# A change to a kernel

A Trainium2 kernel in raw Bass. Each change is traced through the code before it is run; then its result is given, and at the end why.

## The inputs

From the reference program:

~~~python
kernel_name = 'mk_gps_d1_gnn_r8_44b1e4'
~~~

The reference program's inputs, by name, type and shape:

~~~text
x: float32 [1250, 512]
src: int32 [40000]
dst: int32 [40000]
edge_attr_20: float32 [40000, 20]
edge_attr_3: float32 [40000, 3]
edge_weight: float32 [40000]
L0_gnn_W_in2f_s: float32 [128, 128]
L0_gnn_W_in2f_v: float32 [128, 128]
L0_gnn_Wf1: float32 [20, 128]
L0_gnn_bf1: float32 [128]
L0_gnn_Wf2: float32 [128, 768]
L0_gnn_bf2: float32 [768]
L0_gnn_W1_s: float32 [256, 128]
L0_gnn_W1_v: float32 [256, 128]
L0_gnn_W2_s: float32 [128, 128]
L0_gnn_W2_v: float32 [128, 128]
L0_mix_Wq: float32 [512, 512]
L0_mix_Wk: float32 [512, 512]
L0_mix_Wv: float32 [512, 512]
L0_mix_Wo: float32 [512, 512]
L0_mix_bo: float32 [512]
L0_ffn_Ins_tk: float32 [1, 16, 512]
L0_ffn_gate_w: float32 [512, 8]
L0_ffn_expert_w: float32 [8, 512, 512]
L0_ffn_expert_b: float32 [8, 512]
L0_ffn_gamma_w: float32 [8, 512]
L0_ffn_beta_w: float32 [8, 512, 512]
L0_ffn_rmod_w: float32 [512, 8]
~~~

## The kernel

This version passes the check below. Parts that the changes do not touch are left out, as marked.

~~~python
from contextlib import ExitStack
import numpy as np
import concourse.bass as bass
from concourse import mybir
F32 = mybir.dt.float32
F32R = mybir.dt.float32r
BF16 = mybir.dt.bfloat16
I32 = mybir.dt.int32
ALU = mybir.AluOpType
ACT = mybir.ActivationFunctionType
AX_X = mybir.AxisListType.X
ds = bass.ds
# ... lines 13 to 55 left out
def gps_layer(nc, x, src, dst, edge_attr_20, edge_attr_3, edge_weight, W_in2f_s, W_in2f_v, Wf1, bf1, Wf2, bf2,
# ... lines 57 to 62 left out
    NB = 10
# ... lines 64 to 97 left out
    with ctx:
# ... lines 99 to 104 left out
        PS = ctx.enter_context(nc.psum_tensor("PS", [P, 8, 512], F32))
# ... lines 106 to 472 left out
        sv_psum, s_abs, s_ln, s_ready = sem("mixed_psum"), sem("s_abs"), sem("s_log"), sem("s_ready")
# ... lines 474 to 878 left out
        def _(act):
# ... lines 880 to 1013 left out
                if 0 <= t < NB and r == 2:
                    exp_q(t)
                if 0 <= t < NB and r == 4:
                    exp_k(t)
                if exists(i, c + 3):
                    log_part(i, c + 3)
                if exists(i, c + 4):
                    radial(i, c + 4)
                if 0 <= t < NB and r == 4:
                    copy_qT(t)
            bias_rows()
            table_rows(NB - 1)
            radial(0, 0)
            stage_f(2)
            values(NB - 2)
            log_part(0, 0)
            radial(0, 1)
            high(0, 0)
            stage_f(3)
            values(NB - 1)
            log_part(0, 1)
            radial(0, 2)
            stage_f(4)
            radial(0, 3)
            log_part(0, 2)
            for m in range(STEPS):
                filters(m // RING, m % RING)
            def direction_products(q):
                act.wait_ge(g_ready, q + 1)
                for t in range(tiles_in(q)):
                    if q >= MBS:
                        act.wait_ge(summed, tiles(q - MBS) + min(t + 1, tiles_in(q - MBS)))
                    for k in range(3):
                        last = a.activation(message_slot(q)[:, t, k:k + 5:4, :], GB[q % GBS][:, t, 0:k + 3:k + 2, :],
                                            ACT.Copy, scale=record_slot(q)[:, t, 4 * C + k:4 * C + k + 1])
                    last.then_inc(pc_ready, 1)
            for q in range(GROUPS):
                direction_products(q)
            def evac_sums(t):
                act.wait_ge(aT_psum, t + 1)
                if t >= 2:
                    act.wait_ge(sv_psum, t - 1)
                for b in range(2):
                    last = a.activation(AT[:, t % 2, 4 * b:4 * b + 4, 0:NT],
                                        PS[:, 4 * (t % 2) + b, 0:4 * NT].rearrange("p (k n) -> p k n", n=NT), ACT.Copy)
                last.then_inc(aT_ready, 1)
            def ssp_part(t):
                h = t % 2
                act.wait_ge(sv_psum, t + 1)
                if t >= 2:
                    act.wait_ge(s_ready, t - 1)
                a.activation(sz[:, h, 0:NT], PS[:, 4 * h + 2, 0:NT], ACT.Abs).then_inc(s_abs, 1)
                act.wait_ge(s_abs, 2 * t + 1)
                a.activation(sz[:, h, 0:NT], sz[:, h, 0:NT], ACT.Exp, scale=-1.0).then_inc(s_abs, 1)
                act.wait_ge(s_abs, 2 * t + 2)
                a.activation(sz[:, h, 0:NT], sz[:, h, 0:NT], ACT.Ln, bias=half[:, 0:1], scale=0.5).then_inc(s_ln, 1)
            def inverse_std(t):
                act.wait_ge(var2_ready, t + 1)
                r, w, v = rstd[0:NT, t:t + 1], newton[0:NT, t:t + 1], var_eps[0:NT, t:t + 1]
                a.activation(r, v, ACT.Ln).then_inc(std2_step, 1)
                act.wait_ge(std2_step, 5 * t + 1)
                a.activation(r, r, ACT.Exp, scale=-0.5).then_inc(std2_step, 1)
                act.wait_ge(std2_step, 5 * t + 2)
                a.activation(w, r, ACT.Copy, scale=r).then_inc(std2_step, 1)
                act.wait_ge(std2_step, 5 * t + 3)
                a.activation(w, w, ACT.Copy, scale=v).then_inc(std2_step, 1)
                act.wait_ge(std2_step, 5 * t + 4)
                a.activation(w, w, ACT.Copy, scale=-0.5, bias=1.5).then_inc(std2_step, 1)
                act.wait_ge(std2_step, 5 * t + 5)
                a.activation(r, r, ACT.Copy, scale=w).then_inc(rstd2_ready, 1)
            def split_high(e):
                act.wait_ge(we_in[e][0], we_in[e][1] + 16)
                part = slice(e * KD * OUT, (e + 1) * KD * OUT)
                a.activation(we_high[:, part], WR[:, part], ACT.Copy).then_inc(we_split_h, 1)
            def copy_xT(t):
                act.wait_ge(xfT_psum, t + 1)
                if t >= 2:
                    act.wait_ge(logit_psum, t - 1)
                a.activation(xT[:, t % 2, :, :], PS[:, 7, 0:KD * NT].rearrange("p (k n) -> p k n", k=KD), ACT.Copy)\
                    .then_inc(xT_copied, 1)
# ... lines 1094 to 1108 stand in the diff
                act.wait_ge(xg_psum, n + 1)
                if n >= 2:
                    act.wait_ge(eo_psum, n - 1)
                a.activation(xs_high[:, n % 2, :, :].rearrange("p k n -> p (k n)"), PS[:, n % 2, :], ACT.Copy)\
                    .then_inc(xs_ready, 1)
            def slot_result(n):
                act.wait_ge(eo_psum, n + 1)
                if n >= YBS:
                    act.wait_ge(y_out[n % YBS][0], y_out[n % YBS][1] + 16 * (n // YBS))
                a.activation(YB[:, n % YBS, :], PS[:, 2 + n % 2, :], ACT.Copy).then_inc(yb_ready, 1)
            slot_columns(0)
            for n in range(SLOTS):
                if n + 1 < SLOTS:
                    slot_columns(n + 1)
                slot_result(n)
                if n == SHIFT_SLOT:
                    act.wait_ge(shift_ready, 1)
                    a.activation(prob[0:NT], prob[0:NT], ACT.Exp).then_inc(prob_exp, 1)
                if n == COMB_SLOT:
                    for q, (t0, m) in enumerate(quads):
                        act.wait_ge(combT_psum, q + 1)
                        a.activation(comb_t[0:X8, t0:t0 + m, :],
                                     PS[0:X8, 4 + q, 0:m * NT].rearrange("p (t n) -> p t n", t=m),
                                     ACT.Copy).then_inc(combT_ready, 1)
        @block.vector
        def _(dve):
            v = nc.vector
            steps = [0]
            def step(ins):
                steps[0] += 1
                ins.then_inc(dve_step, 1)
                dve.wait_ge(dve_step, steps[0])
            def statistics(ts, part):
                dve.wait_ge(x_in[part], 32)
                for t in ts:
                    last = v.bn_stats(stats[0:NT, t, :], X[0:NT, t, :])
                step(last)
                for t in ts:
                    last = v.bn_aggr(aggr[0:NT, t, :], stats[0:NT, t, :])
                step(last)
                cols = slice(ts[0], ts[-1] + 1)
                v.tensor_scalar(var_eps[0:NT, cols], aggr[0:NT, cols, 1], EPS, None, ALU.add).then_inc(var_ready, 1)
                step(v.tensor_copy(mean[0:NT, cols], aggr[0:NT, cols, 0]))
            def inverse_root(ts, part):
                cols = slice(ts[0], ts[-1] + 1)
                dve.wait_ge(std_ready, part + 1)
                step(v.reciprocal(rstd[0:NT, cols], rstd[0:NT, cols]))
            def normal(t):
                if t >= XNS:
                    dve.wait_ge(xT_psum, t - XNS + 1)
                v.tensor_scalar(XN[0:NT, t % XNS, :], X[0:NT, t, :], mean[0:NT, t:t + 1], rstd[0:NT, t:t + 1],
                                ALU.subtract if t < 2 else ALU.add, ALU.mult).then_inc(xn_ready, 1)
            v.memset(eps_col, EPS)
            step(v.memset(half[:, 0:1], 0.5))
            statistics(range(0, 2), 0)
            inverse_root(range(0, 2), 0)
            normal(0)
            normal(1)
            def receiving_blocks():
                step(v.tensor_copy(srcf, srci))
                step(v.memset(srcf[REM:P, FULL:RC1], 1e6))
                step(v.tensor_scalar(tA, srcf, -float((NT - 1) // 2), 1.0 / NT, ALU.add, ALU.mult))
                step(v.tensor_scalar(tB, tA, 1.5 * 2.0 ** 23, None, ALU.add))
                step(v.tensor_scalar(bkt, tB, -1.5 * 2.0 ** 23, None, ALU.add))
                v.scalar_tensor_tensor(meta[:, 0:RC1, 3], bkt, -float(NT), srcf, ALU.mult, ALU.add)
                step(v.memset(rnk, 0.0))
            def count_block(t):
                mask = block_mask[t]
                step(v.tensor_scalar(mask, bkt, float(t), None, ALU.is_equal))
                step(v.tensor_tensor_scan(tB, ones[:, 0:RC1], mask, 0.0, ALU.mult, ALU.add))
                v.tensor_copy(cnt[:, t:t + 1], tB[:, RC1 - 1:RC1]).then_inc(counts_ready, 1)
                step(v.tensor_tensor(tC, mask, tB, ALU.mult))
                step(v.tensor_tensor(rnk, rnk, tC, ALU.add))
            def block_bases():
                dve.wait_ge(counts_psum, 1)
                step(v.tensor_scalar(pref, PS[:, 7, 0:NB], -1.0, None, ALU.add))
                v.tensor_copy(tot, PS[:, 7, NB:2 * NB]).then_inc(counts_read, 1)
                dve.wait_ge(counts_read, 1)
                step(v.tensor_scalar(ints[:, 0:NB], tot, float(P - 1), None, ALU.add))
                step(v.tensor_scalar(ints[:, 0:NB], ints[:, 0:NB], P.bit_length() - 1, None, ALU.arith_shift_right))
# ... lines 1189 to 1483 left out
                v.tensor_tensor(p[:, :, 4, :], p[:, :, 4, :], p[:, :, 6, :], ALU.add).then_inc(dot_sum, 1)
            def message_d(q):
                n = tiles_in(q)
                vec = GB[q % GBS][:, 0:n, 2:5, :]
                v.tensor_tensor(vec, vec, record_slot(q)[:, :, 2 * C:3 * C].unsqueeze(2).to_broadcast([P, n, 3, C]),
                                ALU.mult).then_inc(d_ready, 1)
            def message_b(q):
                m = message_slot(q)
                dve.wait_ge(dot_sum, 2 * q + 2)
                if q >= MBS:
                    dve.wait_ge(summed, tiles(q - MBS + 1))
                v.tensor_tensor(m[:, :, 3, :], m[:, :, 4, :], record_slot(q)[:, :, 3 * C:4 * C], ALU.mult)\
                    .then_inc(b_ready, 1)
            def flush(r, q):
                c = table_entry(RUN[r])
                word = dve.value_load(goff[0:1, c:c + 1], min_val=0, max_val=(NB - 1) * MSG)
                dve.wait_ge(summed, tiles(q + 1))
                if r:
                    dve.wait_ge(flushed, r)
                dst_ap = acc[0:NT, ds(word, MSG)]
                b = 2 * (r % PSS)
                v.tensor_tensor(dst_ap, dst_ap, PS[0:NT, b:b + 2, :].rearrange("p b n -> p (b n)"), ALU.add)\
                    .then_inc(flushed, 1)
            def messages(q):
                dot_first(q)
                dot_second(q)
                message_d(q)
                message_b(q)
            mixing_weights()
            zero_sums(0)
            for n in range(NB):
                if n < 4:
                    zero_sums(2 * n + 1)
                    zero_sums(2 * n + 2)
                elif n == 4:
                    zero_sums(ZERO_PARTS - 1)
                add_mix(n)
                if n == 6:
                    for c in range(RING):
                        dve.wait_ge(scattered[c], landed(c))
                    dve.wait_ge(empty_scattered, 16 * (NCOL - LOOPED))
                    dve.wait_ge(acc_zero, ZERO_PARTS)
                    scalar_parts(0)
                    for t in range(TPQ):
                        onehot_of(0, t)
                elif n == 7:
                    scalar_parts(1)
                elif n == 8:
                    messages(0)
                    for t in range(TPQ):
                        onehot_of(1, t)
            scalar_parts(2)
            messages(1)
            for t in range(TPQ):
                onehot_of(2, t)
            assert not any(FLUSHED_IN[:3])
            for q in range(3, FLUSH_END):
                new, old = q < GROUPS, q <= GROUPS
                if new:
                    scalar_parts(q)
                    onehot_of(q, 0)
                if old:
                    dot_first(q - 1)
                if old:
                    dot_second(q - 1)
                if new:
                    onehot_of(q, 1)
                if old:
                    message_d(q - 1)
                if new:
                    onehot_of(q, 2)
                if old:
                    message_b(q - 1)
                if new:
                    onehot_of(q, 3)
                for r in FLUSHED_IN[q]:
                    flush(r, LAST_GROUP[r])
            def activate(t):
                dve.wait_ge(s_ln, t + 1)
                if t >= 2:
# ... lines 1564 to 1573 stand in the diff
                step(v.bn_stats(stats[0:NT, t, :], X[0:NT, t, :]))
                step(v.bn_aggr(aggr[0:NT, t, :], stats[0:NT, t, :]))
                v.tensor_scalar(var_eps[0:NT, t:t + 1], aggr[0:NT, t, 1:2], EPS, None, ALU.add).then_inc(var2_ready, 1)
            def normal2(t):
                dve.wait_ge(rstd2_ready, t + 1)
                v.tensor_scalar(XF[0:NT, t, 0:D], X[0:NT, t, :], aggr[0:NT, t, 0:1], rstd[0:NT, t:t + 1], ALU.subtract,
                                ALU.mult).then_inc(xf_ready, 1)
            def read_logits(t):
                dve.wait_ge(logit_psum, t + 1)
                v.scalar_tensor_tensor(raw_logits[0:NT, :], gate_sum[0:NT, :], aggr[0:NT, t, 0:1],
                                       PS[0:NT, logit_bank, logit_at:logit_at + X8], ALU.mult, ALU.add)\
                    .then_inc(logit_read, 1)
                dve.wait_ge(logit_read, t + 1)
                step(v.scalar_tensor_tensor(lg[0:NT, t, :], raw_logits[0:NT, :], rstd[0:NT, t:t + 1], rgam[0:NT, :],
                                            ALU.mult, ALU.add))
            def choose(b):
                t0, n = batches[b]
                ts = slice(t0, t0 + n)
                mine = lg[0:NT, ts, :].unsqueeze(3).to_broadcast([NT, n, X8, X8])
                others = lg[0:NT, ts, :].unsqueeze(2).to_broadcast([NT, n, X8, X8])
                more, same = cmp_a[0:NT, 0:n], cmp_b[0:NT, 0:n]
                v.tensor_tensor(more, others, mine, ALU.is_gt)
                step(v.tensor_tensor(same, others, mine, ALU.is_equal))
                step(v.tensor_tensor(same, same, tie[0:NT].unsqueeze(1).to_broadcast([NT, n, X8, X8]), ALU.mult))
                step(v.tensor_tensor(more, more, same, ALU.add))
                step(v.reduce_sum(rank[0:NT, ts, :], more, AX_X))
                step(v.tensor_scalar(sel[0:NT, ts, :], rank[0:NT, ts, :], 2.0, None, ALU.is_lt))
                if b == 0:
                    dve.wait_ge(tables, 1)
                for t in range(t0, t0 + n):
                    last = v.tensor_tensor(cum[0:NT, t + 1, :], cum[0:NT, t, :], sel[0:NT, t, :], ALU.add)
                    if t + 1 < t0 + n:
                        step(last)
                last.then_inc(sel_ready, 1)
                for k in range(2):
                    last = v.tensor_scalar(pick[0:NT, k, ts, :], rank[0:NT, ts, :], float(1 - k), None, ALU.is_equal)
                step(last)
                step(v.tensor_tensor(picked[0:NT, 1, ts, :], pick[0:NT, 1, ts, :],
                                     own0[0:NT, :].unsqueeze(1).to_broadcast([NT, n, X8]), ALU.mult))
                step(v.reduce_sum(XF[0:NT, ts, D + 1], picked[0:NT, 1, ts, :], AX_X))
            def rows_of(dest, ts, n):
                both = picked[0:NT, :, ts, :]
                step(v.tensor_tensor(both, pick[0:NT, :, ts, :],
                                     place[0:NT, ts, :].unsqueeze(1).to_broadcast([NT, 2, n, X8]), ALU.mult))
                step(v.reduce_sum(rowf[0:NT, :, ts], both, AX_X))
                return v.tensor_copy(dest[0:NT, :, ts], rowf[0:NT, :, ts])
            def places(b):
                t0, n = batches[b]
                ts = slice(t0, t0 + n)
                dve.wait_ge(place_psum, b + 1)
                step(v.tensor_tensor(place[0:NT, ts, :],
                                     PS[0:NT, place_bank[b], 0:n * X8].rearrange("p (t e) -> p t e", t=n),
                                     region0[0:NT, :].unsqueeze(1).to_broadcast([NT, n, X8]), ALU.add))
                rows_of(xrow, ts, n).then_inc(rows_ready, 1)
            def slot_tables():
                dve.wait_ge(total_psum, 1)
                step(v.tensor_copy(etot, PS[:, total_bank, 0:X8]))
                step(v.tensor_scalar(ints[:, 0:X8], etot, float(P - 1), None, ALU.add))
                step(v.tensor_scalar(ints[:, 0:X8], ints[:, 0:X8], P.bit_length() - 1, None, ALU.arith_shift_right))
                step(v.tensor_copy(eslot, ints[:, 0:X8]))
                step(v.tensor_scalar(eslot, eslot, 1.0, -1.0, ALU.max, ALU.add))
                v.scalar_tensor_tensor(elast, etot, -1.0, region0, ALU.add, ALU.add)
                flags = listed.rearrange("p (j e) -> p j e", e=X8)
                step(v.tensor_tensor(flags, eslot.unsqueeze(1).to_broadcast([P, ROUNDS, X8]),
                                     round_no.unsqueeze(2).to_broadcast([P, ROUNDS, X8]), ALU.is_ge))
                step(v.tensor_tensor_scan(places_to, ones[:, 0:LISTED], listed, 0.0, ALU.mult, ALU.add))
                step(v.tensor_tensor(slot_after, slot_no.unsqueeze(2).to_broadcast([P, MORE, LISTED]),
                                     places_to.unsqueeze(1).to_broadcast([P, MORE, LISTED]), ALU.is_ge))
                step(v.reduce_sum(slot_place, slot_after, AX_X))
                step(v.tensor_scalar(slot_round, slot_place, 1.0 / X8, -(X8 - 1.0) / (2.0 * X8), ALU.mult, ALU.add))
                step(v.tensor_scalar(slot_round, slot_round, 1.5 * 2.0 ** 23, None, ALU.add))
                step(v.tensor_scalar(slot_round, slot_round, -1.5 * 2.0 ** 23, None, ALU.add))
                v.scalar_tensor_tensor(slot_pos, slot_round, float(P), slot_pos, ALU.mult, ALU.add)
                step(v.scalar_tensor_tensor(slot_e, slot_round, -float(X8), slot_place, ALU.mult, ALU.add))
                v.tensor_scalar(slot_word, slot_e, float(KD * OUT), None, ALU.mult)
                v.tensor_scalar(slot_own, slot_e, float(P), None, ALU.mult)
                step(v.tensor_scalar(slot_e, slot_e, float(REGION), None, ALU.mult))
                v.tensor_tensor(slot_a, slot_pos, slot_e, ALU.add)
                step(v.tensor_tensor(slot_cmp, slot_e.unsqueeze(2).to_broadcast([P, MORE, X8]),
                                     region0.unsqueeze(1).to_broadcast([P, MORE, X8]), ALU.is_equal))
                step(v.tensor_tensor(slot_x, slot_cmp, elast.unsqueeze(1).to_broadcast([P, MORE, X8]), ALU.mult))
                step(v.reduce_sum(slot_b, slot_x, AX_X))
                v.tensor_tensor(slot_blank, slot_blank, slot_a, ALU.subtract)
                step(v.tensor_tensor(slot_b, slot_a, slot_b, ALU.is_gt))
                step(v.tensor_tensor(slot_blank, slot_blank, slot_b, ALU.mult))
                v.tensor_tensor(slot_row, slot_a, slot_blank, ALU.add).then_inc(slots_ready, 1)
            def shifted_logits():
                step(v.reduce_max(st1[0:NT, :], lg[0:NT], AX_X))
                v.tensor_tensor(prob[0:NT], lg[0:NT], st1[0:NT, :].unsqueeze(2).to_broadcast([NT, NB, X8]), ALU.subtract)\
                    .then_inc(shift_ready, 1)
            def mixture():
                over_e = st1[0:NT, :].unsqueeze(2).to_broadcast([NT, NB, X8])
                dve.wait_ge(prob_exp, 1)
                step(v.reduce_sum(st1[0:NT, :], prob[0:NT], AX_X))
                step(v.reciprocal(st1[0:NT, :], st1[0:NT, :]))
                step(v.tensor_tensor(prob[0:NT], prob[0:NT], over_e, ALU.mult))
                v.tensor_tensor(comb[0:NT], prob[0:NT], sel[0:NT], ALU.mult).then_inc(comb_ready, 1)
                step(v.tensor_tensor(prob[0:NT], prob[0:NT], gam8[0:NT, :].unsqueeze(1).to_broadcast([NT, NB, X8]),
                                     ALU.mult))
                step(v.tensor_tensor(picked[0:NT], pick[0:NT],
                                     prob[0:NT].unsqueeze(1).to_broadcast([NT, 2, NB, X8]), ALU.mult))
                step(v.reduce_sum(cgk[0:NT], picked[0:NT], AX_X))
            def split_low(e):
                dve.wait_ge(we_split_h, e + 1)
                part = slice(e * KD * OUT, (e + 1) * KD * OUT)
                v.tensor_tensor(we_low[:, part], WR[:, part], we_high[:, part].bitcast(F32), ALU.subtract)\
                    .then_inc(we_split_l, 1)
            def slot_low(n):
                dve.wait_ge(xs_ready, n + 1)
                if n >= 2:
                    dve.wait_ge(eo_psum, n - 1)
                v.tensor_tensor(xs_low[:, n % 2, :, :].rearrange("p k n -> p (k n)"), PS[:, n % 2, :],
                                xs_high[:, n % 2, :, :].rearrange("p k n -> p (k n)").bitcast(F32), ALU.subtract)\
                    .then_inc(xl_ready, 1)
            def slot_tokens(n):
                own = float(P * n) if n < X8 else slot_own[:, n - X8:n - X8 + 1]
                dve.wait_ge(*slot_in(n))
                v.scalar_tensor_tensor(token_row[:, n:n + 1], XG[:, n % XGS, D + 1:D + 2], own, XG[:, n % XGS, D:D + 1],
                                       ALU.is_equal, ALU.add).then_inc(token_ready, 1)
            def add_bias(t):
                dve.wait_ge(bias_psum, t + 1)
                if t < EARLY_ADDED:
                    dve.wait_ge(final, 2 * t + 2)
                v.tensor_tensor(X[0:NT, t, :], X[0:NT, t, :], PS[0:NT, 4 + t % 4, :], ALU.add).then_inc(bias_added, 1)
            def add_rows(t):
                dve.wait_ge(yg_in[t % YGS][0], yg_in[t % YGS][1] + 32 * (t // YGS + 1))
                if t >= EARLY_ADDED:
                    dve.wait_ge(bias_added, t + 1)
                for k in range(2):
                    if k:
# ... lines 1704 to 1717 stand in the diff
                        places(b)
                for b in range(len(batches)):
                    if t == PLACED[b] - 1:
                        choose(b)
            slot_tables()
            split_low(0)
            for n in range(SLOTS):
                slot_low(n)
                slot_tokens(n)
                if n + 1 < X8:
                    split_low(n + 1)
                elif n == SHIFT_SLOT - 1:
                    shifted_logits()
                elif n == SHIFT_SLOT + 2:
                    mixture()
                elif n in ADD_SLOTS:
                    add_rows(ADD_SLOTS.index(n))
            for t in range(EARLY_ADDED, NB):
                for b in range(NB):
                    if max(EARLY_ADDED, b - BIAS_LEAD) == t:
                        add_bias(b)
                add_rows(t)
        @block.tensor
        def _(pe):
            te = nc.tensor
            idn = ident[0:NT, 0:NT]
            pe.wait_ge(consts, 1)
            def transpose_x(t):
                pe.wait_ge(xn_ready, t + 1)
                if t >= 2:
                    pe.wait_ge(xT_ready, t - 1)
                for k in range(KD):
                    src_ap = XN[0:NT, t % XNS, 0:C] if k == 0 else XN[0:NT, t % XNS, C + k - 1:D:3]
                    last = te.transpose(PS[:, t % 2, k * NT:(k + 1) * NT], src_ap, idn)
                last.then_inc(xT_psum, 1)
            transpose_x(0)
            transpose_x(1)
            def table_product(t):
                pe.wait_ge(xT_ready, t + 1)
                if t == 0:
                    pe.wait_ge(wsv_in, 32)
                else:
                    pe.wait_ge(tab_ready, t)
                for k in range(KD):
                    last = te.matmul(PS[0:NT, 2, k * C:(k + 1) * C], XTQ[:, t, k, :], wsv[:, min(k, 1), :],
                                     start=True, stop=True)
                last.then_inc(tab_psum, 1)
            def value_product(t):
                if t == 0:
                    pe.wait_ge(wqkv_in[2], 32)
                elif t >= 2:
                    pe.wait_ge(v_ready, t - 1)
                for k in range(KD):
                    last = te.matmul(PS[0:NT, 3 + t % 2, :], XTQ[:, t, k, :], WV[:, k, :], start=(k == 0),
                                     stop=(k == KD - 1))
                last.then_inc(v_psum, 1)
            for t in range(NB - 1):
                if t == 2:
                    transpose_x(2)
                table_product(t)
                if t >= 2:
                    transpose_x(t + 1)
                if t < NB - 2:
                    value_product(t)
                if t == COUNT_TILE:
                    pe.wait_ge(counts_ready, NB)
                    te.matmul(PS[:, 7, 0:NB], ltri[:, :], cnt, start=True, stop=True)
                    te.matmul(PS[:, 7, NB:2 * NB], ones[:, 0:P], cnt, start=True, stop=True).then_inc(counts_psum, 1)
            def query(t, k):
                if k == 0 and t == 0:
                    pe.wait_ge(wqkv_in[0], 32)
                elif k == 0:
                    pe.wait_ge(qT_ready, t)
                last = te.matmul(PS[0:NT, 6, :], XTQ[:, t, k, :], WQ[:, k, :], start=(k == 0), stop=(k == KD - 1))
                if k == KD - 1:
                    last.then_inc(q_psum, 1)
            def key(t, k):
                if k == 0 and t == 0:
                    pe.wait_ge(wqkv_in[1], 32)
                    pe.wait_ge(router_mix_read, 3)
# ... lines 1798 to 1966 left out
            pe.wait_ge(fT_ready, STEPS)
            pe.wait_ge(w_act, STEPS)
            pe.wait_ge(w_dve, STEPS * (STEP - 1))
            def sums(q):
                runs = run_of_tile(q)
                pe.wait_ge(onehot, tiles(q + 1))
                pe.wait_ge(d_ready, q + 1)
                for t, (r, n) in enumerate(runs):
                    if n == 0 and r >= PSS:
                        pe.wait_ge(flushed, r - PSS + 1)
                    elif n == 0 and r == PSS - 1:
                        pe.wait_ge(mix_added, NB)
                    te.matmul(PS[0:NT, 2 * (r % PSS), :], OH[q % OHS][:, t, 0:NT],
                              GB[q % GBS][:, t, 1:5, :].rearrange("p k n -> p (k n)"),
                              start=(n == 0), stop=(n == SIZES[RUN[r][0]] - 1))
                pe.wait_ge(b_ready, q + 1)
                for t, (r, n) in enumerate(runs):
                    te.matmul(PS[0:NT, 2 * (r % PSS) + 1, :], OH[q % OHS][:, t, 0:NT],
                              message_slot(q)[:, t, 0:4, :].rearrange("p k n -> p (k n)"),
                              start=(n == 0), stop=(n == SIZES[RUN[r][0]] - 1)).then_inc(summed, 1)
            for q in range(GROUPS):
                sums(q)
            def transpose_sums(t):
                if t >= 2:
                    pe.wait_ge(aT_ready, t - 1)
                if t - 4 in PLACED:
                    pe.wait_ge(rows_ready, PLACED.index(t - 4) + 1)
                for k in range(8):
                    last = te.transpose(PS[:, 4 * (t % 2) + k // 4, (k % 4) * NT:(k % 4 + 1) * NT],
                                        acc[0:NT, t * MSG + k * C:t * MSG + (k + 1) * C], idn)
                last.then_inc(aT_psum, 1)
            def first_mixing(t):
                h, bank = t % 2, 4 * (t % 2) + 2
                pe.wait_ge(aT_ready, t + 1)
                if t >= 2:
                    pe.wait_ge(s_ready, t - 1)
                    pe.wait_ge(x1_ready, t - 1)
                for k in range(2):
                    te.matmul(PS[:, bank, 0:NT], w1s[:, k, :], AT[:, h, 7 * k, 0:NT], start=(k == 0), stop=(k == 1))
                for i in range(3):
                    for k in range(2):
                        last = te.matmul(PS[0:NT, bank, (1 + i) * C:(2 + i) * C], AT[:, h, 4 - 3 * k + i, 0:NT],
                                         w1v[:, k, :], start=(k == 0), stop=(k == 1))
                last.then_inc(sv_psum, 1)
            def second_mixing(t):
                pe.wait_ge(s_ready, t + 1)
                if t:
                    pe.wait_ge(x1_ready, t)
                te.matmul(PS[0:NT, 3, 0:C], S1[:, t % 2, 0:NT], w2s[:, :], start=True, stop=True).then_inc(g_psum, 1)
            def transpose_x1(t):
                pe.wait_ge(x1_ready, t + 1)
                if t:
                    pe.wait_ge(xT_copied, t)
                    pe.wait_ge(logit_read, t)
                for k in range(KD):
                    last = te.transpose(PS[:, 7, k * NT:(k + 1) * NT], X[0:NT, t, k * P:(k + 1) * P], idn)
                last.then_inc(xfT_psum, 1)
            def router_logits(t):
                pe.wait_ge(xT_copied, t + 1)
                for k in range(KD):
                    last = te.matmul(PS[0:NT, logit_bank, logit_at:logit_at + X8], xT[:, t % 2, k, :], gate[:, k, :],
                                     start=(k == 0), stop=(k == KD - 1))
                last.then_inc(logit_psum, 1)
            def earlier_choices(b):
                t0, n = batches[b]
                pe.wait_ge(sel_ready, b + 1)
                pe.wait_ge(aT_ready, min(PLACED[b] + 3, NB))
                if b:
                    pe.wait_ge(rows_ready, b)
                chosen, passed = [x[0:NT, t0:t0 + n, :].rearrange("p t e -> p (t e)") for x in (sel, cum)]
                te.matmul(PS[0:NT, place_bank[b], 0:n * X8], ltri[0:NT, 0:NT], chosen, start=True, stop=False)
                te.matmul(PS[0:NT, place_bank[b], 0:n * X8], ones[0:NT, 0:NT], passed, start=False, stop=True)\
                    .then_inc(place_psum, 1)
                if b == len(batches) - 1:
                    pe.wait_ge(xT_copied, NB)
                    pe.wait_ge(logit_read, NB)
                    te.matmul(PS[:, total_bank, 0:X8], ones[0:NT, 0:P], cum[0:NT, NB, :], start=True, stop=True)\
                        .then_inc(total_psum, 1)
            pe.wait_ge(flushed, RUNS)
            transpose_sums(0)
# ... lines 2047 to 2062 stand in the diff
            def slot_transposes(n):
                pe.wait_ge(*slot_in(n))
                if n >= 2:
                    pe.wait_ge(xl_ready, n - 1)
                for k in range(KD):
                    last = te.transpose(PS[:, n % 2, k * P:(k + 1) * P], XG[:, n % XGS, k * P:(k + 1) * P], ident[:, :])
                last.then_inc(xg_psum, 1)
            def slot_product(n):
                if n < X8:
                    word = n * KD * OUT
                    pe.wait_ge(we_split_h, n + 1)
                else:
                    pe.wait_ge(slots_ready, 1)
                    word = pe.value_load(slot_word[0:1, n - X8:n - X8 + 1], min_val=0, max_val=(X8 - 1) * KD * OUT)
                wh, wl = [w[:, ds(word, KD * OUT)].rearrange("p (k n) -> p k n", k=KD) for w in (we_high, we_low)]
                if n >= 2:
                    pe.wait_ge(yb_ready, n - 1)
                terms = [(xs_high, wh, k) for k in range(KD)] + [(xs_high, wl, k) for k in range(KD)]
                terms += [(xs_low, wh, k) for k in range(KD)]
                for j, (x, w, k) in enumerate(terms):
                    if j == 0:
                        pe.wait_ge(xs_ready, n + 1)
                    elif j == KD and n < X8:
                        pe.wait_ge(we_split_l, n + 1)
                    elif j == 2 * KD:
                        pe.wait_ge(xl_ready, n + 1)
                    last = te.matmul(PS[:, 2 + n % 2, :], x[:, n % 2, k, :], w[:, k, :], start=(j == 0),
                                     stop=(j == len(terms) - 1))
                last.then_inc(eo_psum, 1)
            slot_transposes(0)
            for n in range(SLOTS):
                if n + 1 < SLOTS:
                    slot_transposes(n + 1)
                slot_product(n)
                if n == COMB_SLOT:
                    pe.wait_ge(comb_ready, 1)
                    for u in range(NB):
                        last = te.transpose(PS[0:X8, 4 + u // 4, (u % 4) * NT:(u % 4 + 1) * NT], comb[0:NT, u, :], idn)
                        if u % 4 == 3 or u == NB - 1:
                            last.then_inc(combT_psum, 1)
            pe.wait_ge(combT_ready, 3)
            for t in range(NB):
                if t >= 4:
                    pe.wait_ge(bias_added, t - 3)
                te.matmul(PS[0:NT, 4 + t % 4, :], comb_t[0:X8, t, :], bb[0:X8, :], start=True, stop=True)\
                    .then_inc(bias_psum, 1)
_INS = ["x", "src", "dst", "edge_attr_20", "edge_attr_3", "edge_weight", "L0_gnn_W_in2f_s", "L0_gnn_W_in2f_v",
        "L0_gnn_Wf1", "L0_gnn_bf1", "L0_gnn_Wf2", "L0_gnn_bf2", "L0_gnn_W1_s", "L0_gnn_W1_v", "L0_gnn_W2_s",
        "L0_gnn_W2_v", "L0_mix_Wq", "L0_mix_Wk", "L0_mix_Wv", "L0_mix_Wo", "L0_mix_bo", "L0_ffn_Ins_tk",
        "L0_ffn_gate_w", "L0_ffn_expert_w", "L0_ffn_expert_b", "L0_ffn_gamma_w", "L0_ffn_beta_w", "L0_ffn_rmod_w"]
def kernel(**inputs):
    import concourse.bacc as bacc
    from concourse.bass_utils import run_bass_kernel_spmd
    nc = bacc.Bacc("TRN2", target_bir_lowering=False, num_devices=1)
    arrays, args = {}, []
    for name in _INS:
        a = np.ascontiguousarray(inputs[name])
        arrays[f"in_{name}"] = a
        args.append(nc.dram_tensor(f"in_{name}", a.shape, mybir.dt.from_np(a.dtype), kind="ExternalInput").ap())
    shape = tuple(np.shape(inputs["x"]))
    args.append(nc.dram_tensor("out_0", shape, F32, kind="ExternalOutput").ap())
    gps_layer(nc, *args)
    return run_bass_kernel_spmd(nc, [arrays], core_ids=[0]).results[0]["out_0"]
~~~

## The check

Each version is built for the chip and then run in the instruction-level simulator with its race detector on. The run must end, and the outputs must be finite and agree with the reference within bounds. A version can fail by a data race, a semaphore race, a deadlock, NaN or inf, wrong values, a read of memory that it has not written, or a refusal by the build. The simulator fills memory that was never written with NaN and refuses most reads of bytes that still belong to an earlier tile.

## Change 1, to the kernel above

~~~diff
--- before.py
+++ after.py
@@ -1094,15 +1094,15 @@
             act.wait_ge(summed, NCOL)
             evac_sums(0)
             evac_sums(1)
-            ssp_part(0)
             for t in range(NB + 1):
+                if t < NB:
+                    ssp_part(t)
+                if t >= 1:
+                    copy_xT(t - 1)
                 if t + 2 < NB:
                     evac_sums(t + 2)
-                if t >= 1:
-                    inverse_std(t - 1)
-                    copy_xT(t - 1)
-                if t + 1 < NB:
-                    ssp_part(t + 1)
+                if t < NB:
+                    inverse_std(t)
             for e in range(X8):
                 split_high(e)
             def slot_columns(n):
@@ -1564,10 +1564,11 @@
                     dve.wait_ge(g_psum, t - 1)
                 v.scalar_tensor_tensor(S1[:, t % 2, 0:NT], PS[:, 4 * (t % 2) + 2, 0:NT], 0.0, sz[:, t % 2, 0:NT],
                                        ALU.max, ALU.add).then_inc(s_ready, 1)
-            def add_gnn(t):
+            def add_vectors(t):
                 xi = X[0:NT, t, C:D].rearrange("p (c i) -> p c i", i=3)
-                dve.wait_ge(sv_psum, t + 1)
+                dve.wait_ge(s_abs, 2 * t + 1)
                 v.tensor_tensor(xi, xi, PS[0:NT, 4 * (t % 2) + 2, C:D].rearrange("p (i c) -> p c i", i=3), ALU.add)
+            def add_scalars(t):
                 dve.wait_ge(g_psum, t + 1)
                 v.tensor_tensor(X[0:NT, t, 0:C], X[0:NT, t, 0:C], PS[0:NT, 3, 0:C], ALU.add).then_inc(x1_ready, 1)
                 dve.wait_ge(x1_ready, t + 1)
@@ -1704,14 +1705,15 @@
                         dve.wait_ge(final, 2 * t + 1)
                     v.scalar_tensor_tensor(X[0:NT, t, :], token_rows(t)[0:NT, k * D:(k + 1) * D], cgk[0:NT, k, t:t + 1], X[0:NT, t, :],
                                            ALU.mult, ALU.add).then_inc(final, 1)
-            activate(0)
             for t in range(NODE_STEPS):
                 if t < NB:
-                    add_gnn(t)
-                if t + 1 < NB:
-                    activate(t + 1)
+                    add_vectors(t)
                 if 1 <= t < NB + 1:
                     normal2(t - 1)
+                if t < NB:
+                    activate(t)
+                    add_scalars(t)
+                if 1 <= t < NB + 1:
                     read_logits(t - 1)
                 for b in range(len(batches)):
                     if t == PLACED[b]:
@@ -2047,16 +2049,16 @@
             transpose_sums(1)
             first_mixing(0)
             for t in range(NODE_STEPS):
+                if 1 <= t < NB + 1:
+                    transpose_x1(t - 1)
                 if t + 2 < NB:
                     transpose_sums(t + 2)
-                if t + 1 < NB:
-                    first_mixing(t + 1)
-                if 1 <= t < NB + 1:
-                    transpose_x1(t - 1)
                 if t < NB:
                     second_mixing(t)
                 if 1 <= t < NB + 1:
                     router_logits(t - 1)
+                if t + 1 < NB:
+                    first_mixing(t + 1)
                 for b in range(len(batches)):
                     if t == PLACED[b]:
                         earlier_choices(b)
~~~

### Trace

1. The diff, hunk by hunk.
 - ACT loop: the leading `ssp_part(0)` goes. Each trip becomes `ssp_part(t)`, `copy_xT(t-1)`, `evac_sums(t+2)`, `inverse_std(t)`. Touched, among others: `sz`, `AT`, `xT`, `rstd`, `newton`, PSUM banks 0, 1, 2, 4, 5, 6, 7, and `sv_psum`, `s_abs`, `s_ln`, `aT_ready`, `xT_copied`, `std2_step`, `rstd2_ready`.
 - DVE `add_gnn` splits into `add_vectors` (bank 2 or 6, `X[..C:D]`, waits `s_abs` instead of `sv_psum`) and `add_scalars` (bank 3, `X[..0:C]`, then statistics).
 - DVE loop: `add_vectors(t)`, `normal2(t-1)`, `activate(t)`, `add_scalars(t)`, `read_logits(t-1)`, then the unchanged batch work.
 - PE loop: `transpose_x1(t-1)` moves first, `first_mixing(t+1)` moves behind `router_logits(t-1)`.

2. Do the trips cover the same tiles? ACT runs t = 0..10: `ssp_part` 0..9, `copy_xT` 0..9, `evac_sums` 2..9 after the two leading ones, `inverse_std` 0..9. DVE runs `add_vectors`, `activate`, `add_scalars` 0..9, `normal2` and `read_logits` 0..9. PE runs `first_mixing(0)` and then 1..9. Each once, ascending, so every counting wait keeps its meaning.

3. Does trip 0 start? PE issues both transposes of sums and `first_mixing(0)` (`aT_ready` 1), giving `sv_psum` 1. ACT `ssp_part(0)` gives `s_abs` 1, 2 and `s_ln` 1, then `evac_sums(2)` needs `aT_psum` 3 and `sv_psum` 1. PE `transpose_sums(2)` needs `aT_ready` 1, already there. DVE `add_vectors(0)` needs `s_abs` 1, `activate(0)` gives `s_ready` 1, PE `second_mixing(0)` gives `g_psum` 1, `add_scalars(0)` gives `x1_ready` 1 and `var2_ready` 1, and ACT `inverse_std(0)` runs. PE `first_mixing(1)` needs `aT_ready` 2 from the leading `evac_sums(1)`. No cycle.

4. A middle trip, t = 5.
 - PE: `transpose_x1(4)` needs `x1_ready` 5 (DVE trip 4), `xT_copied` 4 (ACT trip 4, `copy_xT(3)`), `logit_read` 4 (DVE trip 4, `read_logits(3)`). `transpose_sums(7)` needs `aT_ready` 6 (ACT trip 3).
 - ACT: `ssp_part(5)` needs `sv_psum` 6 (end of PE trip 4) and `s_ready` 4. `copy_xT(4)` needs `xfT_psum` 5 (start of PE trip 5) and `logit_psum` 3. `evac_sums(7)` needs `aT_psum` 8 (PE trip 5) and `sv_psum` 6.
 - DVE: `add_vectors(5)` needs `s_abs` 11; `normal2(4)` needs `rstd2_ready` 5 (ACT trip 4); `activate(5)` needs `s_ln` 6 and `g_psum` 4; `add_scalars(5)` needs `g_psum` 6.
 - PE: `second_mixing(5)` needs `s_ready` 6 and `x1_ready` 5; `router_logits(4)` needs `xT_copied` 5, which `copy_xT(4)` gives ahead of ACT's `inverse_std(5)`; `first_mixing(6)` needs `aT_ready` 7, `s_ready` 5, `x1_ready` 5.
 - `inverse_std(5)` waits for `var2_ready` 6, and nothing that chain needs comes behind it on ACT. `read_logits(4)` gets `logit_psum` 5 from PE trip 5. All edges point to the same trip in order or an earlier one.

5. The last trips and the batches. In trip 10 PE runs `transpose_x1(9)` and `router_logits(9)`, ACT `copy_xT(9)`, DVE `normal2(9)` and `read_logits(9)`. For a batch placed at P, `earlier_choices` waits for `sel_ready`, set by `choose` in DVE trip P-1, and for `aT_ready` min(P+3, 10), set by `evac_sums(P+2)` in ACT trip P. That ACT call needs only `copy_xT(P-1)` and `transpose_sums(P+2)`, both earlier in trip P. `places` in DVE trip P waits for the resulting `place_psum`; DVE's earlier `add_scalars(P)`, which runs only for P below `NB`, needs only `second_mixing(P)`. `transpose_sums(P+4)`, which runs only for P+4 below `NB`, waits `rows_ready` in PE trip P+2. The definitions of `PLACED`, `place_bank` and `NODE_STEPS` are left out; these relative positions hold for any value of P.

6. Does `add_vectors` collide with ACT on bank 2 or 6? The PSUM page says that a ScalarE read against a VectorE read of one bank and quadrant is an error too. The Abs of tile t reads bank `4 * h + 2`, as does `add_vectors(t)`. `s_abs` is raised by Abs to 2t+1 and by Exp to 2t+2; Exp and Ln touch only `sz`. `dve.wait_ge(s_abs, 2 * t + 1)` is therefore met only when Abs(t) is complete, since ACT itself waits between the steps. Only ACT raises it in the printed lines. ACT had waited `sv_psum` t+1 before Abs, so the matmuls are covered transitively despite the dropped wait.

7. Can `first_mixing(t+1)` overwrite that bank too early? It reuses the bank of tile t-1, whose readers are Abs, `add_vectors` and `activate` of t-1. Its waits for tile number u = t+1 are `s_ready` u-1 and `x1_ready` u-1, meaning `activate(u-2)` and `add_scalars(u-2)` are done. `add_vectors(u-2)` precedes both on VectorE's strict FIFO and has read its bank when they finish; Abs precedes `activate` through `s_ln`. Held.

8. In the changed PE loop bank 3 has one writer, `second_mixing(t)`, which waits `x1_ready` t, that is `add_scalars(t-1)` has read. `add_scalars(t)` waits `g_psum` t+1. For bank 7, `transpose_x1(t)` waits `xT_copied` t and `logit_read` t. The line that sets `logit_bank` is left out. If it is bank 7, `router_logits` follows `xT_copied` t+1, and `read_logits` follows `logit_psum`, so ACT, DVE and PE take turns. PE's relative order of `second_mixing(t)` and `router_logits(t-1)` is not altered, nor DVE's of the bank-3 read and the logit read.

9. Small buffers. `S1[:, t%2]`: `activate(t)` waits `g_psum` t-1, the reader two tiles back. `sz`: `ssp_part(t)` waits `s_ready` t-1. `AT`: `evac_sums(t)` waits `sv_psum` t-1. `xT`: `copy_xT(t)` waits `logit_psum` t-1. All still give exactly the two-deep distance.

10. Is `X` whole for the statistics? `add_vectors(t)` writes `C:D` with no increment; `bn_stats` reads the row after `x1_ready` t+1, raised by the later `add_scalars(t)`. The VectorE page warns that back-to-back read-after-write is stale, but also that one intervening op removes it; here `normal2`, `activate` and `add_scalars` lie between, the last of them awaited. PE's `transpose_x1(t)` hangs on the same increment. `normal2(t-1)` reads `aggr[t-1]`, which `step` closed in trip t-1, and `rstd[t-1]` behind `rstd2_ready` t. `read_logits(t-1)` comes after that `normal2`, so its `rstd` read is covered.

11. `inverse_std(t)` keeps its 5t+k ladder on `std2_step`: five increments per tile, the sixth op raising `rstd2_ready`. Its columns belong to tile t alone. No operand form is new: the PSUM read in `add_vectors` is the old one, with one PSUM input.

12. Weighing: no cycle on any traced trip and no reader left unguarded. The riskiest new access is DVE's early read of bank 2 or 6 in `add_vectors`, closed by `dve.wait_ge(s_abs, 2 * t + 1)`; the remaining doubt is the unseen bank assignments. The forecast is a pass.

Verdict before the run: it passes the check (chance of passing: 90 in 100).

### Result

The version passed the check.

## Why change 1 passed

A near version failed with a data race:

~~~text
PsumBankConflict: PSUM bank conflict (core 0): Activation READ(PS) and the earlier DVE READ(PS) both use PSUM bank 2, partitions 0-31, and nothing orders them: the earlier instruction is DVE instruction #1702 and engine Activation is only synchronized with DVE instructions through #1701.
Prior Instruction I-13831 : DVE TensorTensor wait:S[mixed_psum]>=1 out=[dt.float32@X_set+128:[[5120, 125], [1, 384]]] in=[dt.float32@X_set+128:[[5120, 125], [1, 384]], dt.float32@PS_set+1152:[[4096, 125], [1, 128], [128, 3]]] op=AluOpType.add 
[cut]
~~~

From that version to this one:

~~~diff
--- before.py
+++ after.py
@@ -1567,5 +1567,5 @@
             def add_vectors(t):
                 xi = X[0:NT, t, C:D].rearrange("p (c i) -> p c i", i=3)
-                dve.wait_ge(sv_psum, t + 1)
+                dve.wait_ge(s_abs, 2 * t + 1)
                 v.tensor_tensor(xi, xi, PS[0:NT, 4 * (t % 2) + 2, C:D].rearrange("p (i c) -> p c i", i=3), ALU.add)
             def add_scalars(t):
~~~

The weak place is `add_vectors(t)`, which now precedes `activate(t)` on VectorE. Before the change, `activate(t)`, with its `dve.wait_ge(s_ln, t + 1)`, preceded `add_gnn(t)`. The Abs read of the same bank was therefore over before VectorE read bank `4 * (t % 2) + 2`. With that order gone, in the near version ScalarE's Abs of `PS[:, 4 * h + 2, 0:NT]` and VectorE's read of `PS[0:NT, 4 * (t % 2) + 2, C:D]` are both released by `sv_psum`.

`dve.wait_ge(s_abs, 2 * t + 1)` restores the order. Abs(t) raises `s_abs` to 2t+1, Exp and Ln do not touch PSUM, and ACT had already waited for `sv_psum` t+1, so the matmuls are covered as well.

The near version differs only in this line, with `dve.wait_ge(sv_psum, t + 1)`. Its message names the TensorTensor add with `wait:S[mixed_psum]>=1`, reading PS at offset 1152 = 2·512 + 128 (bank 2, tile 0). It sets this against an Activation READ of bank 2, partitions 0-31. The cut message does not print that instruction; Abs(0) is likely.

The rule is in the PSUM page and in the message: two engines must not access one bank and quadrant at the same time, two reads included.

On a chip. No chip run of this version is shown, and a pass in the simulator leaves that open.

The trace in hindsight. The forecast was right, and step 6 decided it: the near version's run shows the collision that its wait closes.

Step 5 is false in "That ACT call needs only `copy_xT(P-1)` and `transpose_sums(P+2)`": `evac_sums(P+2)` also waits for `sv_psum` P+1, from `first_mixing(P)` at the end of PE trip P-1, and follows `ssp_part(P)`. No cycle results. For P above 7 the step is also false in "set by `evac_sums(P+2)` in ACT trip P" and in "these relative positions hold for any value of P": `evac_sums` ends at tile 9, so `aT_ready` 10 comes from `evac_sums(9)` in ACT trip 7, which is earlier still.

Step 6 is false in "Exp and Ln touch only `sz`": Ln also reads `half` as its bias. Neither touches PSUM, so the conclusion stands.

Step 10 is false for t = 0 in "here `normal2`, `activate` and `add_scalars` lie between": `normal2` does not run in trip 0, so only the other two do.

Steps 5 and 8 rested on left-out lines (`PLACED`, `place_bank`, `NODE_STEPS`, `logit_bank`); the pass settles those doubts for the simulator only.

To carry over. When a PSUM read on one engine is moved ahead of an instruction whose wait had ordered it after another engine's read of the same bank, check that the moved read waits for that other read's own completion and not only for the matmul that filled the bank.
